# A change to a kernel

A Trainium2 kernel in Tile. Each change is traced through the code before it is run; then its result is given, and at the end why.

## The inputs

From the reference program:

~~~python
kernel_name = 'mk_sandwich_d1_jaxref_r4_0ae248'
_drawn_inputs = setup_inputs
def setup_inputs(seed: int=0):
    np.random.seed(seed)
    _w = jnp.asarray
    def _L0_attn_setup():
        import jax, jax.numpy as jnp
        import numpy as np
        B, S, D = (4, 512, 256)
        H, K = (16, 64)
        EPS = 0.001
        key = jax.random.key(seed)
        ks = jax.random.split(key, 11)
        s = 0.02
        return {'x': jax.random.normal(ks[0], (B, S, D), jnp.float32), 'Wq': jax.random.normal(ks[1], (D, H, K), jnp.float32) * s, 'bq': jnp.zeros((H, K), jnp.float32), 'Wk': jax.random.normal(ks[2], (D, H, K), jnp.float32) * s, 'bk': jnp.zeros((H, K), jnp.float32), 'Wv': jax.random.normal(ks[3], (D, H, K), jnp.float32) * s, 'bv': jnp.zeros((H, K), jnp.float32), 'Wo': jax.random.normal(ks[4], (H, K, D), jnp.float32) * s, 'bo': jnp.zeros((D,), jnp.float32), 'gamma': jnp.ones((D,), jnp.float32), 'beta': jnp.zeros((D,), jnp.float32)}
    _L0_attn_in = _L0_attn_setup()
    def _L0_ffn_setup():
        import jax, jax.numpy as jnp
        import numpy as np
        DIM = 256
        HIDDEN = 768
        SCALE = 1.0 / 127.0
        def _dequant(w_int, dtype):
            return w_int.astype(dtype) * jnp.asarray(SCALE, dtype)
        key = jax.random.key(seed)
        k_x, k_g, k_u, k_d = jax.random.split(key, 4)
        x = jax.random.normal(k_x, (4, 512, DIM), dtype=jnp.float32)
        w_gate = jax.random.randint(k_g, (HIDDEN, DIM), -127, 128, dtype=jnp.int32)
        w_up = jax.random.randint(k_u, (HIDDEN, DIM), -127, 128, dtype=jnp.int32)
        w_down = jax.random.randint(k_d, (DIM, HIDDEN), -127, 128, dtype=jnp.int32)
        return {'x': x, 'w_gate': w_gate, 'w_up': w_up, 'w_down': w_down}
    _L0_ffn_in = _L0_ffn_setup()
    _d = {'L0_attn_x': _L0_attn_in['x'], 'L0_attn_Wq': _L0_attn_in['Wq'], 'L0_attn_bq': _L0_attn_in['bq'], 'L0_attn_Wk': _L0_attn_in['Wk'], 'L0_attn_bk': _L0_attn_in['bk'], 'L0_attn_Wv': _L0_attn_in['Wv'], 'L0_attn_bv': _L0_attn_in['bv'], 'L0_attn_Wo': _L0_attn_in['Wo'], 'L0_attn_bo': _L0_attn_in['bo'], 'L0_attn_gamma': _L0_attn_in['gamma'], 'L0_attn_beta': _L0_attn_in['beta'], 'L0_ffn_w_gate': _L0_ffn_in['w_gate'], 'L0_ffn_w_up': _L0_ffn_in['w_up'], 'L0_ffn_w_down': _L0_ffn_in['w_down']}
    _x0 = _d['L0_attn_x']
    _d['L0_attn_x'] = jax.random.normal(jax.random.fold_in(jax.random.key(seed), 1), (2, 2048, 256), dtype=_x0.dtype)
    del _x0
    return _d
def setup_inputs(seed=0):
    import zlib
    import numpy as np
    out = dict(_drawn_inputs(seed))
    spreads = {'L0_attn_bq': (0.0, 0.8),
     'L0_attn_bk': (0.0, 2.0),
     'L0_attn_bv': (0.0, 0.349),
     'L0_attn_bo': (0.0, 0.1),
     'L0_attn_gamma': (1.0, 0.2),
     'L0_attn_beta': (0.0, 0.1)}
    factors = {'L0_attn_Wq': 8.0, 'L0_attn_Wk': 8.0, 'L0_attn_Wv': 8.0}
    for name, (base, spread) in spreads.items():
        noise = np.random.default_rng([zlib.crc32(name.encode()), seed]).standard_normal(out[name].shape)
        drawn = base * np.exp(spread * noise) if base else spread * noise
        out[name] = jnp.asarray(drawn.astype(out[name].dtype))
    for name, factor in factors.items():
        out[name] = (out[name] * factor).astype(out[name].dtype)
    return out
~~~

## The kernel

This version passes the check below.

~~~python
from contextlib import ExitStack
import concourse.bass as bass
import concourse.tile as tile
from concourse import mybir
from concourse.masks import make_identity
from concourse._compat import with_exitstack
F32 = mybir.dt.float32
F32R = mybir.dt.float32r
I32 = mybir.dt.int32
AF = mybir.ActivationFunctionType
ALU = mybir.AluOpType
AX = mybir.AxisListType
PSUM = bass.MemoryType.PSUM
P = 128
LN_EPS = 1e-5
ATTN_EPS = 1e-3
WSCALE = 1.0 / 127.0
@with_exitstack
def kernel_body(
    ctx: ExitStack,
    tc: tile.TileContext,
    x: bass.AP,
    Wq: bass.AP,
    bq: bass.AP,
    Wk: bass.AP,
    bk: bass.AP,
    Wv: bass.AP,
    bv: bass.AP,
    Wo: bass.AP,
    bo: bass.AP,
    gamma: bass.AP,
    beta: bass.AP,
    w_gate: bass.AP,
    w_up: bass.AP,
    w_down: bass.AP,
    out: bass.AP,
):
    nc = tc.nc
    B, S, D = x.shape
    H, K = Wq.shape[1:]
    HID = w_gate.shape[0]
    DC = D // P
    NT = S // P
    NP = H // 2
    QB = 512
    NQ = S // QB
    QT = QB // P
    HC = HID // P
    TB = 512
    TT = TB // P
    NC = S // TB
    QSCALE = float(K) ** -0.5
    assert K == 64 and DC == 2 and NT == 16 and NQ == 4 and NP % 2 == 0
    const = ctx.enter_context(tc.tile_pool(name="const", bufs=1))
    st = ctx.enter_context(tc.tile_pool(name="st", bufs=3))
    dram = ctx.enter_context(tc.tile_pool(name="dram", bufs=1, space=bass.MemoryType.DRAM))
    ident = const.tile([P, P], F32, name="ident")
    make_identity(nc, ident)
    ones = const.tile([P, K], F32, name="ones")
    nc.vector.memset(ones, 1.0)
    attn_dram = dram.tile([B, NC, P, TT, D], F32, name="attn_dram")
    x1_dram = dram.tile([B, NC, P, TT, D], F32, name="x1_dram")
    xT_dram = dram.tile([B, NC, P, 2, DC, TB], F32, name="xT_dram")
    wg_dram = dram.tile([P, 2, DC, HID], F32, name="wg_dram")
    wu_dram = dram.tile([P, 2, DC, HID], F32, name="wu_dram")
    wd_dram = dram.tile([P, 2, HC, D], F32, name="wd_dram")
    mvx = [const.tile([P, NT, 2], F32, name=f"mvx{b}") for b in range(B)]
    rsx = [const.tile([P, NT], F32, name=f"rsx{b}") for b in range(B)]
    def f32(t):
        return t.bitcast(F32)
    def ln_stats(src_tiles, mv, t0):
        for i, s in enumerate(src_tiles):
            bs = st.tile([P, 6], F32, tag="bs", name="bs")
            nc.vector.bn_stats(out=bs, in_=s)
            nc.vector.bn_aggr(out=mv[:, t0 + i, :], in_=bs)
    def ln_rstd(rs, var, n, eps):
        v = st.tile([P, n], F32, tag=f"nv{n}", name="nv")
        nc.vector.tensor_scalar(v, var, eps, None, ALU.add)
        g = st.tile([P, n], I32, tag=f"ng{n}", name="ng")
        nc.vector.tensor_scalar(g, v.bitcast(I32), -0.5, 1597463007.0, ALU.mult, ALU.add)
        h = st.tile([P, n], F32, tag=f"nh{n}", name="nh")
        nc.vector.tensor_scalar(h, v, -0.5, None, ALU.mult)
        y = g.bitcast(F32)
        for i in range(4):
            t = st.tile([P, n], F32, tag=f"nt{n}", name="nt")
            nc.vector.tensor_tensor(t, h, y, ALU.mult)
            t2 = st.tile([P, n], F32, tag=f"nu{n}", name="nu")
            nc.vector.tensor_tensor(t2, t, y, ALU.mult)
            d = rs if i == 3 else st.tile([P, n], F32, tag=f"ny{n}", name="ny")
            nc.vector.scalar_tensor_tensor(d, t2, 1.5, y, ALU.add, ALU.mult)
            y = d
    def ln_apply(dst, src, mean, rstd):
        nc.vector.tensor_scalar(dst, src, mean, rstd, ALU.subtract, ALU.mult)
    def x_like(ap, b, c):
        return ap[b, c * TB : (c + 1) * TB, :].rearrange("(t p) d -> p t d", p=P)
    def x_chunk(b, c):
        return x_like(x, b, c)
    def rows(ap, n):
        return ap.unsqueeze(1).to_broadcast([P, n, D])
    aw = ctx.enter_context(tc.tile_pool(name="aw", bufs=1))
    kp = ctx.enter_context(tc.tile_pool(name="kp", bufs=6))
    op = ctx.enter_context(tc.tile_pool(name="op", bufs=1))
    sp = ctx.enter_context(tc.tile_pool(name="sp", bufs=2))
    hd = ctx.enter_context(tc.tile_pool(name="hd", bufs=1))
    ps_m = ctx.enter_context(tc.tile_pool(name="ps_m", bufs=2, space=PSUM))
    def bank():
        return ps_m.tile([P, 512], F32, tag="m", name="misc")
    bo_bc = aw.tile([P, D], F32, name="bo_bc")
    nc.gpsimd.dma_start(out=bo_bc, in_=bo.partition_broadcast(P))
    gamma_bc = aw.tile([P, D], F32, name="gamma_bc")
    nc.gpsimd.dma_start(out=gamma_bc, in_=gamma.partition_broadcast(P))
    beta_bc = aw.tile([P, D], F32, name="beta_bc")
    nc.gpsimd.dma_start(out=beta_bc, in_=beta.partition_broadcast(P))
    bq_sb = aw.tile([P, NP], F32, name="bq_sb")
    nc.gpsimd.dma_start(out=bq_sb, in_=bq.rearrange("(g t) k -> (t k) g", t=2))
    bk_sb = aw.tile([P, NP], F32, name="bk_sb")
    nc.gpsimd.dma_start(out=bk_sb, in_=bk.rearrange("(g t) k -> (t k) g", t=2))
    xh = aw.tile([P, DC, S], F32R, tag="xh", name="xh")
    xl = aw.tile([P, DC, S], F32R, tag="xl", name="xl")
    acc = aw.tile([P, NT, D], F32, name="acc")
    wo, accs, raws, ctxs = {}, {}, {}, {}
    def split(dst, src):
        nc.scalar.copy(dst[:, 0], src)
        nc.vector.tensor_tensor(dst[:, 1], src, f32(dst[:, 0]), ALU.subtract)
    def sum_item(u):
        ps = bank()
        a = accs.pop(u)
        for e in range(2):
            nc.tensor.matmul(
                ps[e * K : (e + 1) * K, :], ones, a[:, e, :], start=True, stop=True
            )
        nc.vector.reciprocal(ps, ps)
        cx = op.tile([P, QB], F32, tag="cx", name="cx")
        nc.vector.tensor_tensor(cx, ps, raws.pop(u), ALU.mult)
        t = op.tile([P, 2, QB], F32R, tag="cs", name="cs")
        split(t, cx)
        ctxs[u] = t
    def wo_item(u, half):
        b, p, c = u
        t = ctxs[u]
        w = wo[b, p]
        ps = bank().rearrange("p (q d) -> p q d", q=2)
        for i in range(2):
            s = slice((2 * half + i) * P, (2 * half + i + 1) * P)
            for n, (ci, wi) in enumerate(((0, 0), (0, 1), (1, 0))):
                nc.tensor.matmul(
                    ps[:, i, :], t[:, ci, s], w[:, wi, :], start=n == 0, stop=n == 2
                )
        t0 = TT * c + 2 * half
        a = acc[:, t0 : t0 + 2, :]
        nc.vector.tensor_tensor(a, ps, a if p else rows(bo_bc, 2), ALU.add)
        if p == NP - 1:
            nc.sync.dma_start(
                out=attn_dram[b, c, :, 2 * half : 2 * half + 2, :],
                in_=a,
            )
        if half == 1:
            ctxs.pop(u)
    def head_jobs(b, j):
        c, half = j // 2, j % 2
        t0 = 2 * half
        h = {}
        def norm(dst, src, eps):
            mv = st.tile([P, 2, 2], F32, tag="mvh", name="mvh")
            ln_stats([src[:, i, :] for i in range(2)], mv, 0)
            rs = st.tile([P, 2], F32, tag="rsh", name="rsh")
            ln_rstd(rs, mv[:, :, 1], 2, eps)
            for i in range(2):
                ln_apply(dst[:, i, :], src[:, i, :], mv[:, i, 0:1], rs[:, i : i + 1])
        def j0():
            h["x"] = hd.tile([P, 2, D], F32, tag="hx", name="hx")
            nc.sync.dma_start(out=h["x"], in_=x_chunk(b, c)[:, t0 : t0 + 2, :])
            h["y"] = hd.tile([P, 2, D], F32, tag="hy", name="hy")
            nc.sync.dma_start(out=h["y"], in_=attn_dram[b, c, :, t0 : t0 + 2, :])
        def j1():
            h["l"] = hd.tile([P, 2, D], F32, tag="hl", name="hl")
            for i in range(2):
                k = c * TT + t0 + i
                ln_apply(
                    h["l"][:, i, :], h["x"][:, i, :], mvx[b][:, k, 0:1], rsx[b][:, k : k + 1]
                )
            nc.gpsimd.tensor_tensor(h["y"], h["y"], h["l"], ALU.add)
        def j2():
            a = hd.tile([P, 2, D], F32, tag="hl", name="ha")
            norm(a, h["y"], ATTN_EPS)
            nc.gpsimd.tensor_tensor(a, a, rows(gamma_bc, 2), ALU.mult)
            nc.gpsimd.tensor_tensor(a, a, rows(beta_bc, 2), ALU.add)
            h["a"] = a
        def j3():
            g = hd.tile([P, 2, D], F32, tag="hy", name="hg")
            norm(g, h["a"], LN_EPS)
            nc.gpsimd.tensor_tensor(h["x"], h["x"], g, ALU.add)
            nc.sync.dma_start(out=x1_dram[b, c, :, t0 : t0 + 2, :], in_=h["x"])
        def j4():
            h["n"] = hd.tile([P, 2, D], F32, tag="hl", name="hn")
            norm(h["n"], h["x"], LN_EPS)
        def j5():
            ps = bank()
            for dc in range(DC):
                for i in range(2):
                    nc.tensor.transpose(
                        ps[:, (2 * dc + i) * P : (2 * dc + i + 1) * P],
                        h["n"][:, i, dc * P : (dc + 1) * P],
                        ident,
                    )
            t = hd.tile([P, 2, 512], F32R, tag="ht", name="ht")
            split(t, ps)
            for w in range(2):
                nc.sync.dma_start(
                    out=xT_dram[b, c, :, w, :, t0 * P : (t0 + 2) * P],
                    in_=f32(t[:, w, :]).rearrange("p (d n) -> p d n", d=DC),
                )
        return [j0, j1, j2, j3, j4, j5]
    def prep_jobs():
        jobs = []
        def piece(w, dst, o, i0):
            src = hd.tile([P, 2 * P], I32, tag="wi", name="wi")
            nc.sync.dma_start(out=src, in_=w[o * P : (o + 1) * P, i0 * P : (i0 + 2) * P])
            f = hd.tile([P, 2 * P], F32, tag="wf", name="wf")
            nc.vector.tensor_copy(f, src)
            ps = bank()
            for i in range(2):
                nc.tensor.transpose(ps[:, i * P : (i + 1) * P], f[:, i * P : (i + 1) * P], ident)
            t = hd.tile([P, 2, 2 * P], F32R, tag="wt", name="wt")
            split(t, ps[:, : 2 * P])
            for k in range(2):
                nc.sync.dma_start(
                    out=dst[:, k, i0 : i0 + 2, o * P : (o + 1) * P],
                    in_=f32(t[:, k, :]).rearrange("p (i n) -> p i n", i=2),
                )
        for w, dst, no, ni in (
            (w_gate, wg_dram, HC, DC),
            (w_up, wu_dram, HC, DC),
            (w_down, wd_dram, DC, HC),
        ):
            for o in range(no):
                for i0 in range(0, ni, 2):
                    jobs.append(lambda w=w, dst=dst, o=o, i0=i0: piece(w, dst, o, i0))
        return jobs
    fwt = {}
    def load_ffn(which):
        if which < 2:
            t = aw.tile([P, 2, DC, HID], F32R, tag=("xh", "xl")[which], name=f"fw{which}")
            nc.sync.dma_start(out=f32(t), in_=(wg_dram, wu_dram)[which])
        else:
            i = 2 * (which - 2)
            t = kp.tile([P, 2, 2, D], F32R, tag="T1", name=f"fw{which}")
            nc.sync.dma_start(out=f32(t), in_=wd_dram[:, :, i : i + 2, :])
        fwt[which] = t
    units = [(b, p, c) for b in range(B) for p in range(NP) for c in range(NQ)]
    last = units[-1]
    with ExitStack() as actx:
        bw = actx.enter_context(tc.tile_pool(name="bw", bufs=1))
        wp = actx.enter_context(tc.tile_pool(name="wp", bufs=2))
        xcp = actx.enter_context(tc.tile_pool(name="xcp", bufs=1))
        qp = actx.enter_context(tc.tile_pool(name="qp", bufs=2))
        vp = actx.enter_context(tc.tile_pool(name="vp", bufs=5))
        natp = actx.enter_context(tc.tile_pool(name="natp", bufs=1))
        ptp = actx.enter_context(tc.tile_pool(name="ptp", bufs=5))
        ps_s = actx.enter_context(tc.tile_pool(name="ps_s", bufs=3, space=PSUM))
        ps_t = actx.enter_context(tc.tile_pool(name="ps_t", bufs=2, space=PSUM))
        ps_pv = actx.enter_context(tc.tile_pool(name="ps_pv", bufs=1, space=PSUM))
        bv_bc = bw.tile([P, H * K], F32, name="bv_bc")
        nc.gpsimd.dma_start(
            out=bv_bc, in_=bv.rearrange("h k -> (h k)").partition_broadcast(P)
        )
        T2 = []
        for i in range(2):
            t = bw.tile([K + 1, 2, TB], F32R, name=f"T2_{i}")
            nc.vector.memset(f32(t[K : K + 1, :, :]), 1.0)
            T2.append(t)
        wqk, wv, T1, QA, QBt, V, nm, pts, pvs = ({} for _ in range(9))
        def raw_w():
            return wp.tile([P, 512], F32, tag="raw", name="raw_w", bufs=1)
        def load_wqk(b, p):
            r = raw_w().rearrange("p (i c n) -> p i c n", i=2, c=DC)
            for i, w in enumerate((Wq, Wk)):
                nc.sync.dma_start(
                    out=r[:, i].rearrange("p c (h k) -> p c h k", k=K),
                    in_=w[:, 2 * p : 2 * p + 2, :].rearrange("(c p) h k -> p c h k", p=P),
                )
            t = wp.tile([P, 2, 2, DC, P], F32R, tag="wqk", name="wqk")
            split(t, r)
            wqk[b, p] = t
        def load_wv(b, pg):
            r = raw_w().rearrange("p (c n) -> p c n", c=DC)
            nc.sync.dma_start(
                out=r.rearrange("p c (h k) -> p c h k", k=K),
                in_=Wv[:, 4 * pg : 4 * pg + 4, :].rearrange("(c p) h k -> p c h k", p=P),
            )
            t = wp.tile([P, 2, DC, 4 * K], F32R, tag="wv", name="wv", bufs=1)
            split(t, r)
            wv[b, pg] = t
        def load_wo(b, p):
            r = raw_w()[:, :D]
            nc.sync.dma_start(
                out=r, in_=Wo[2 * p : 2 * p + 2].rearrange("t k d -> (t k) d")
            )
            t = op.tile([P, 2, D], F32R, tag="wo", name="wo", bufs=2)
            split(t, r)
            wo[b, p] = t
        def x_load(b, c):
            t = xcp.tile([P, TT, D], F32, tag="xc", name="xc")
            nc.sync.dma_start(out=t, in_=x_chunk(b, c))
            return t
        def x_stats(b, c, t):
            ln_stats([t[:, i, :] for i in range(TT)], mvx[b], c * TT)
            ln_rstd(
                rsx[b][:, c * TT : (c + 1) * TT], mvx[b][:, c * TT : (c + 1) * TT, 1], TT, LN_EPS
            )
        def x_norm(b, c, t):
            for i in range(TT):
                k = c * TT + i
                nc.gpsimd.tensor_scalar(
                    t[:, i, :], t[:, i, :], mvx[b][:, k, 0:1], rsx[b][:, k : k + 1],
                    ALU.subtract, ALU.mult,
                )
        def x_item(c, dc, t):
            ps = bank()
            for i in range(TT):
                nc.tensor.transpose(
                    ps[:, i * P : (i + 1) * P], t[:, i, dc * P : (dc + 1) * P], ident
                )
            s = slice(c * TB, (c + 1) * TB)
            nc.scalar.copy(xh[:, dc, s], ps)
            nc.vector.tensor_tensor(xl[:, dc, s], ps, f32(xh[:, dc, s]), ALU.subtract)
        def proj(w, i, c):
            ps = bank()
            s = slice(c * TB, (c + 1) * TB)
            n = 0
            for dc in range(DC):
                for wi, xx in ((0, xh), (0, xl), (1, xh)):
                    nc.tensor.matmul(
                        ps, w[:, wi, i, dc, :], xx[:, dc, s], start=n == 0, stop=n == 5
                    )
                    n += 1
            return ps
        def nat(ps, bias):
            h = natp.tile([P, TB], F32R, tag="nath", name="nath")
            nc.scalar.activation(h, ps, AF.Identity, bias=bias)
            l = natp.tile([P, TB], F32R, tag="natl", name="natl")
            nc.vector.scalar_tensor_tensor(l, ps, bias, f32(h), ALU.add, ALU.subtract)
            return h, l
        def k_item(b, p, c):
            t = kp.tile([P, 2, TB], F32R, tag="T1", name="T1")
            h, l = nat(proj(wqk[b, p], 1, c), bk_sb[:, p : p + 1])
            for e in range(2):
                r = slice(e * K, (e + 1) * K)
                nc.sync.dma_start(out=f32(t[0:K, e, :]), in_=f32(h[r, :]))
                nc.sync.dma_start(out=f32(t[K:P, e, :]), in_=f32(l[r, :]))
            T1[b, p, c] = t
        def t2_copy(u, j):
            nc.sync.dma_start(out=f32(T2[j % 2][0:K, :, :]), in_=f32(T1[u[0], u[1], j][0:K, :, :]))
        def q_item(b, p, c):
            h, l = nat(proj(wqk[b, p], 0, c), bq_sb[:, p : p + 1])
            a = qp.tile([P, 2, QB], F32R, tag="QA", name="QA")
            t = qp.tile([K + 1, 2, QB], F32R, tag="QB", name="QB")
            for e in range(2):
                r = slice(e * K, (e + 1) * K)
                nc.sync.dma_start(out=f32(a[0:K, e, :]), in_=f32(h[r, :]))
                nc.sync.dma_start(out=f32(a[K:P, e, :]), in_=f32(h[r, :]))
                nc.sync.dma_start(out=f32(t[0:K, e, :]), in_=f32(l[r, :]))
            QA[b, p, c], QBt[b, p, c] = a, t
        def v_item(b, pg, vi):
            c = vi // 2
            if vi % 2 == 0:
                V[b, pg, c] = vp.tile([P, 4, 4 * K], F32, tag="v", name="v")
            ps = bank().rearrange("p (t n) -> p t n", t=2)
            for j in range(2):
                s = slice((2 * vi + j) * P, (2 * vi + j + 1) * P)
                n = 0
                for dc in range(DC):
                    for xx, wi in ((xh, 0), (xh, 1), (xl, 0)):
                        nc.tensor.matmul(
                            ps[:, j, :], xx[:, dc, s], wv[b, pg][:, wi, dc, :],
                            start=n == 0, stop=n == 5,
                        )
                        n += 1
            t0 = (2 * vi) % 4
            nc.vector.tensor_tensor(
                V[b, pg, c][:, t0 : t0 + 2, :],
                ps,
                bv_bc[:, pg * 4 * K : (pg + 1) * 4 * K].unsqueeze(1).to_broadcast([P, 2, 4 * K]),
                ALU.add,
            )
        def max_piece(u, i):
            b, p, c = u
            if i == 0:
                nm[u] = sp.tile([P, 2, QT, 4], F32, tag="nm", name="nm")
            kc, e, qt = i // 8, (i // 4) % 2, i % 4
            s = ps_s.tile([P, 512], F32, tag="s", name="s")
            nc.tensor.matmul(
                s,
                QA[u][:, e, qt * P : (qt + 1) * P],
                T1[b, p, kc][:, e, :],
                start=True,
                stop=True,
            )
            nc.vector.tensor_reduce(nm[u][:, e, qt, kc : kc + 1], s, AX.X, ALU.max, negate=True)
        def m_item(u):
            n8 = sp.tile([P, 2 * QT], F32, tag="n8", name="n8")
            nc.vector.tensor_reduce(
                n8, nm.pop(u).rearrange("p e q c -> p (e q) c"), AX.X, ALU.min
            )
            for e in range(2):
                ps = bank()
                for qt in range(QT):
                    j = e * QT + qt
                    nc.tensor.transpose(ps[0:1, qt * P : (qt + 1) * P], n8[:, j : j + 1], ident)
                nc.scalar.copy(QBt[u][K : K + 1, e, :], ps[0:1, :])
        def scores(u, kt):
            b, p, c = u
            pt = ptp.tile([P, 2, QB], F32, tag="pt", name="pt")
            j = kt // 4
            s = slice((kt % 4) * P, (kt % 4 + 1) * P)
            for e in range(2):
                ps = ps_t.tile([P, QB], F32, tag="t", name="t")
                nc.tensor.matmul(ps, T1[b, p, j][:, e, s], QA[u][:, e, :], start=True, stop=False)
                nc.tensor.matmul(ps, T2[j % 2][:, e, s], QBt[u][:, e, :], start=False, stop=True)
                nc.scalar.activation(pt[:, e, :], ps, AF.Exp, scale=QSCALE)
            pts[u, kt] = pt
            if kt == 1:
                accs[u] = sp.tile([P, 2, QB], F32, tag="acc", name="accs")
                nc.gpsimd.tensor_tensor(accs[u], pts[u, 0], pt, ALU.add)
            elif kt > 1:
                nc.gpsimd.tensor_tensor(accs[u], accs[u], pt, ALU.add)
        def pv(u, kt):
            b, p, c = u
            if kt == 0:
                pvs[u] = ps_pv.tile([P, QB], F32, tag="pv", name="pv")
            pt = pts.pop((u, kt))
            v = V[b, p // 2, kt // 4]
            for e in range(2):
                n = (p % 2) * 2 * K + e * K
                nc.tensor.matmul(
                    pvs[u][e * K : (e + 1) * K, :],
                    v[:, kt % 4, n : n + K],
                    pt[:, e, :],
                    start=kt == 0,
                    stop=kt == NT - 1,
                )
            if kt == NT - 1:
                raws[u] = op.tile([P, QB], F32, tag="raw", name="raw")
                nc.scalar.copy(raws[u], pvs.pop(u))
        prep = prep_jobs()
        def items(g):
            b, p, c = units[g]
            at = {}
            def put(step, f, *a):
                at.setdefault(step, []).append(lambda: f(*a))
            for j in range(1, NC):
                put(4 * j - 3, t2_copy, units[g], j)
            if g > 0:
                put(2, sum_item, units[g - 1])
                put(4, wo_item, units[g - 1], 0)
                put(5, wo_item, units[g - 1], 1)
            if g + 1 < len(units):
                put(0, q_item, *units[g + 1])
                put(13, t2_copy, units[g + 1], 0)
                put(14, m_item, units[g + 1])
            if b == 0 and 2 <= g and prep:
                put(11, prep.pop(0))
            if b == 1 and 2 <= p and c < 2 and (p - 2) * 2 + c < 2 * NC:
                for s, f in zip((1, 3, 6, 9, 12, 15), head_jobs(0, (p - 2) * 2 + c)):
                    put(s, f)
            left = len(units) - g
            if left <= 2:
                steps = ((1, 2, 3, 4, 5, 7), (8, 9, 10, 11, 12, 14))
                for i in range(2):
                    for s, f in zip(steps[i], head_jobs(1, 2 * (2 - left) + i)):
                        put(s, f)
            if left == 2:
                for i in range(4):
                    put(2 + 2 * i, load_ffn, i)
            if left == 1:
                put(6, load_ffn, 4)
            if b == 0 and p in (1, 2):
                j = (p - 1) * NQ + c
                if j < NC:
                    put(4, lambda j=j: x_stats(1, j, x_load(1, j)))
            nb, npair = (b, p + 1) if p + 1 < NP else (b + 1, 0)
            if nb == B:
                return at
            if c == 0:
                put(1, load_wo, nb, npair)
                put(2, load_wqk, nb, npair)
            if nb == b:
                k = {0: {}, 1: {7: 0}, 2: {7: 1}, 3: {5: 2, 9: 3}}[c]
                vsteps = {0: (12,), 1: (12,), 2: (), 3: (5, 6, 9, 10, 13, 14)}
            else:
                if c in (1, 2):
                    for j in ((0, 1, 2), (3,))[c - 1]:
                        tiles = {}
                        def norm(j=j, tiles=tiles):
                            tiles[0] = x_load(nb, j)
                            x_norm(nb, j, tiles[0])
                        put((1, 5, 9, 1)[j], norm)
                        for dc in range(DC):
                            put(
                                (4, 8, 12, 4)[j] + dc,
                                lambda j=j, dc=dc, tiles=tiles: x_item(j, dc, tiles[0]),
                            )
                k = {0: {}, 1: {}, 2: {7: 0, 10: 1}, 3: {5: 2, 9: 3}}[c]
                vsteps = {0: (), 1: (), 2: (12, 13), 3: (5, 6, 9, 10, 13, 14)}
            for s, j in k.items():
                put(s, k_item, nb, npair, j)
            if npair % 2 == 0:
                if c == 0:
                    put(3, load_wv, nb, npair // 2)
                done = sum(len(vsteps[i]) for i in range(c))
                for j, s in enumerate(vsteps[c]):
                    put(s, v_item, nb, npair // 2, done + j)
            return at
        npieces = [0] * NT
        for i in range(32):
            npieces[3 + i * 11 // 32] += 1
        first = units[0]
        load_wqk(0, 0)
        for c in range(NC):
            t = x_load(0, c)
            x_stats(0, c, t)
            x_norm(0, c, t)
            for dc in range(DC):
                x_item(c, dc, t)
            if c == 0:
                q_item(*first)
                load_wv(0, 0)
                load_wo(0, 0)
            k_item(0, 0, c)
            if c == 0:
                t2_copy(first, 0)
            if c > 0:
                for i in range(8):
                    max_piece(first, 8 * (c - 1) + i)
                v_item(0, 0, 2 * c - 2)
                v_item(0, 0, 2 * c - 1)
        for i in range(24, 32):
            max_piece(first, i)
        m_item(first)
        v_item(0, 0, 6)
        v_item(0, 0, 7)
        for g, u in enumerate(units):
            at = items(g)
            done = 0
            for kt in range(NT):
                scores(u, kt)
                if g + 1 < len(units):
                    for _ in range(npieces[kt]):
                        max_piece(units[g + 1], done)
                        done += 1
                for f in at.get(kt, []):
                    f()
                if kt % 2 == 0:
                    w = u if kt else (units[g - 1] if g else None)
                    if w is not None:
                        for k in ((kt - 2) % NT, (kt - 1) % NT):
                            pv(w, k)
        pv(last, NT - 2)
        pv(last, NT - 1)
    fs = ctx.enter_context(tc.tile_pool(name="fs", bufs=2))
    fh = ctx.enter_context(tc.tile_pool(name="fh", bufs=10))
    ps_g = ctx.enter_context(tc.tile_pool(name="ps_g", bufs=2, space=PSUM))
    ps_f = ctx.enter_context(tc.tile_pool(name="ps_f", bufs=2, space=PSUM))
    chunks = [(b, c) for b in range(B) for c in range(NC)]
    xTs, hTs, x1s = {}, {}, {}
    def ffn_load(ch):
        b, c = chunks[ch]
        t = fs.tile([P, 2, DC, TB], F32R, tag="xT", name="xT")
        nc.sync.dma_start(out=f32(t), in_=xT_dram[b, c])
        xTs[ch] = t
        t = fs.tile([P, TT, D], F32, tag="x1", name="x1")
        nc.sync.dma_start(out=t, in_=x1_dram[b, c])
        x1s[ch] = t
    def gate_up(ch, hc):
        xT = xTs[ch]
        gp = ps_g.tile([P, TB], F32, tag="g", name="gp")
        up = ps_g.tile([P, TB], F32, tag="u", name="up")
        for ps, w in ((gp, fwt[0]), (up, fwt[1])):
            n = 0
            for dc in range(DC):
                for wi, xi in ((0, 0), (0, 1), (1, 0)):
                    nc.tensor.matmul(
                        ps,
                        w[:, wi, dc, hc * P : (hc + 1) * P],
                        xT[:, xi, dc, :],
                        start=n == 0,
                        stop=n == 5,
                    )
                    n += 1
        sg = fs.tile([P, TB], F32, tag="sg", name="sg")
        nc.scalar.activation(sg, gp, AF.Sigmoid, scale=WSCALE)
        gs = fs.tile([P, TB], F32, tag="gs", name="gs")
        nc.vector.scalar_tensor_tensor(gs, gp, WSCALE, sg, ALU.mult, ALU.mult)
        hf = fs.tile([P, TB], F32, tag="hf", name="hf")
        nc.vector.scalar_tensor_tensor(hf, up, WSCALE * WSCALE, gs, ALU.mult, ALU.mult)
        t = fh.tile([P, 2, TB], F32R, tag="hT", name="hT")
        split(t, hf)
        hTs[ch, hc] = t
    def down(ch, g):
        b, c = chunks[ch]
        fp = ps_f.tile([P, 2, D], F32, tag="f", name="fp")
        for i in range(2):
            s = slice((2 * g + i) * P, (2 * g + i + 1) * P)
            n = 0
            for hc in range(HC):
                for hi, wi in ((0, 0), (0, 1), (1, 0)):
                    nc.tensor.matmul(
                        fp[:, i, :],
                        hTs[ch, hc][:, hi, s],
                        fwt[2 + hc // 2][:, wi, hc % 2, :],
                        start=n == 0,
                        stop=n == 3 * HC - 1,
                    )
                    n += 1
        mv = st.tile([P, 2, 2], F32, tag="mvo", name="mvo")
        ln_stats([fp[:, i, :] for i in range(2)], mv, 0)
        rs = st.tile([P, 2], F32, tag="rso", name="rso")
        ln_rstd(rs, mv[:, :, 1], 2, LN_EPS)
        o = fs.tile([P, 2, D], F32, tag="o", name="o")
        for i in range(2):
            ln_apply(o[:, i, :], fp[:, i, :], mv[:, i, 0:1], rs[:, i : i + 1])
        eng = nc.vector if ch == len(chunks) - 1 else nc.gpsimd
        eng.tensor_tensor(o, o, x1s[ch][:, 2 * g : 2 * g + 2, :], ALU.add)
        nc.sync.dma_start(
            out=x_like(out, b, c)[:, 2 * g : 2 * g + 2, :], in_=o
        )
    rest = [lambda: sum_item(last), None, lambda: wo_item(last, 0), lambda: wo_item(last, 1)]
    for j in range(4, 8):
        for f in head_jobs(1, j):
            rest += [f]
    work = []
    for ch in range(len(chunks)):
        for hc in range(HC):
            work.append((gate_up, ch, hc))
            if ch > 0 and hc == 1:
                work += [(down, ch - 1, g) for g in range(TT // 2)]
    work += [(down, len(chunks) - 1, g) for g in range(TT // 2)]
    ffn_load(0)
    for f, ch, i in work:
        f(ch, i)
        if f is gate_up:
            if i == 2 and ch + 1 < len(chunks):
                ffn_load(ch + 1)
            if rest:
                job = rest.pop(0)
                if job:
                    job()
_INS = [
    "L0_attn_x",
    "L0_attn_Wq",
    "L0_attn_bq",
    "L0_attn_Wk",
    "L0_attn_bk",
    "L0_attn_Wv",
    "L0_attn_bv",
    "L0_attn_Wo",
    "L0_attn_bo",
    "L0_attn_gamma",
    "L0_attn_beta",
    "L0_ffn_w_gate",
    "L0_ffn_w_up",
    "L0_ffn_w_down",
]
_OUTS = [((2, 2048, 256), "float32")]
def kernel(**inputs):
    import numpy as _np
    import concourse.bacc as _bacc
    import concourse.tile as _tile
    from concourse import mybir as _mybir
    from concourse.bass_utils import run_bass_kernel_spmd as _run
    nc = _bacc.Bacc("TRN2", target_bir_lowering=False, num_devices=1)
    arrays, args = {}, []
    for name in _INS:
        a = _np.ascontiguousarray(inputs[name])
        arrays[f"in_{name}_dram"] = a
        args.append(
            nc.dram_tensor(
                f"in_{name}_dram", a.shape, _mybir.dt.from_np(a.dtype), kind="ExternalInput"
            ).ap()
        )
    for i, (shape, dtype) in enumerate(_OUTS):
        dt = _mybir.dt.from_np(_np.dtype(dtype))
        args.append(nc.dram_tensor(f"out_{i}_dram", shape, dt, kind="ExternalOutput").ap())
    with _tile.TileContext(nc) as tc:
        kernel_body(tc, *args)
    r = _run(nc, [arrays], core_ids=[0])
    got = tuple(r.results[0][f"out_{i}_dram"] for i in range(len(_OUTS)))
    return got[0]
~~~

## The check

Each version is built for the chip and then run in the instruction-level simulator with its race detector on. The run must end, and the outputs must be finite and agree with the reference within bounds. A version can fail by a data race, a semaphore race, a deadlock, NaN or inf, wrong values, a read of memory that it has not written, or a refusal by the build. The simulator fills memory that was never written with NaN and refuses most reads of bytes that still belong to an earlier tile. Tile gives a tile its slot at its first write; tiles of one tag take their slots in the order in which the code first writes them, while other ready work may be reordered; a deadlock over slots is found when the kernel is built.

## Change 1, to the kernel above

~~~diff
--- before.py
+++ after.py
@@ -66,6 +66,7 @@
     wd_dram = dram.tile([P, 2, HC, D], F32, name="wd_dram")
     mvx = [const.tile([P, NT, 2], F32, name=f"mvx{b}") for b in range(B)]
     rsx = [const.tile([P, NT], F32, name=f"rsx{b}") for b in range(B)]
+    nbx = [const.tile([P, NT], F32, name=f"nbx{b}") for b in range(B)]
     def f32(t):
         return t.bitcast(F32)
     def ln_stats(src_tiles, mv, t0):
@@ -73,7 +74,8 @@
             bs = st.tile([P, 6], F32, tag="bs", name="bs")
             nc.vector.bn_stats(out=bs, in_=s)
             nc.vector.bn_aggr(out=mv[:, t0 + i, :], in_=bs)
-    def ln_rstd(rs, var, n, eps):
+    def ln_rstd(rs, nb, mv, n, eps):
+        var = mv[:, :, 1]
         v = st.tile([P, n], F32, tag=f"nv{n}", name="nv")
         nc.vector.tensor_scalar(v, var, eps, None, ALU.add)
         g = st.tile([P, n], I32, tag=f"ng{n}", name="ng")
@@ -81,16 +83,17 @@
         h = st.tile([P, n], F32, tag=f"nh{n}", name="nh")
         nc.vector.tensor_scalar(h, v, -0.5, None, ALU.mult)
         y = g.bitcast(F32)
-        for i in range(4):
+        for i in range(3):
             t = st.tile([P, n], F32, tag=f"nt{n}", name="nt")
             nc.vector.tensor_tensor(t, h, y, ALU.mult)
             t2 = st.tile([P, n], F32, tag=f"nu{n}", name="nu")
             nc.vector.tensor_tensor(t2, t, y, ALU.mult)
-            d = rs if i == 3 else st.tile([P, n], F32, tag=f"ny{n}", name="ny")
+            d = rs if i == 2 else st.tile([P, n], F32, tag=f"ny{n}", name="ny")
             nc.vector.scalar_tensor_tensor(d, t2, 1.5, y, ALU.add, ALU.mult)
             y = d
-    def ln_apply(dst, src, mean, rstd):
-        nc.vector.tensor_scalar(dst, src, mean, rstd, ALU.subtract, ALU.mult)
+        nc.vector.scalar_tensor_tensor(nb, mv[:, :, 0], -1.0, rs, ALU.mult, ALU.mult)
+    def ln_apply(dst, src, rstd, nbias):
+        nc.scalar.activation(dst, src, AF.Identity, bias=nbias, scale=rstd)
     def x_like(ap, b, c):
         return ap[b, c * TB : (c + 1) * TB, :].rearrange("(t p) d -> p t d", p=P)
     def x_chunk(b, c):
@@ -156,6 +159,8 @@
             )
         if half == 1:
             ctxs.pop(u)
+    def wide(name):
+        return hd.tile([P, 2, 512], F32, tag="ht", name=name)
     def head_jobs(b, j):
         c, half = j // 2, j % 2
         t0 = 2 * half
@@ -164,9 +169,10 @@
             mv = st.tile([P, 2, 2], F32, tag="mvh", name="mvh")
             ln_stats([src[:, i, :] for i in range(2)], mv, 0)
             rs = st.tile([P, 2], F32, tag="rsh", name="rsh")
-            ln_rstd(rs, mv[:, :, 1], 2, eps)
+            nb = st.tile([P, 2], F32, tag="nbh", name="nbh")
+            ln_rstd(rs, nb, mv, 2, eps)
             for i in range(2):
-                ln_apply(dst[:, i, :], src[:, i, :], mv[:, i, 0:1], rs[:, i : i + 1])
+                ln_apply(dst[:, i, :], src[:, i, :], rs[:, i : i + 1], nb[:, i : i + 1])
         def j0():
             h["x"] = hd.tile([P, 2, D], F32, tag="hx", name="hx")
             nc.sync.dma_start(out=h["x"], in_=x_chunk(b, c)[:, t0 : t0 + 2, :])
@@ -177,7 +183,7 @@
             for i in range(2):
                 k = c * TT + t0 + i
                 ln_apply(
-                    h["l"][:, i, :], h["x"][:, i, :], mvx[b][:, k, 0:1], rsx[b][:, k : k + 1]
+                    h["l"][:, i, :], h["x"][:, i, :], rsx[b][:, k : k + 1], nbx[b][:, k : k + 1]
                 )
             nc.gpsimd.tensor_tensor(h["y"], h["y"], h["l"], ALU.add)
         def j2():
@@ -203,7 +209,7 @@
                         h["n"][:, i, dc * P : (dc + 1) * P],
                         ident,
                     )
-            t = hd.tile([P, 2, 512], F32R, tag="ht", name="ht")
+            t = wide("ht").bitcast(F32R)
             split(t, ps)
             for w in range(2):
                 nc.sync.dma_start(
@@ -214,14 +220,14 @@
     def prep_jobs():
         jobs = []
         def piece(w, dst, o, i0):
-            src = hd.tile([P, 2 * P], I32, tag="wi", name="wi")
+            src = hd.tile([P, 2, D], F32, tag="hx", name="wi")[:, 0, :].bitcast(I32)
             nc.sync.dma_start(out=src, in_=w[o * P : (o + 1) * P, i0 * P : (i0 + 2) * P])
-            f = hd.tile([P, 2 * P], F32, tag="wf", name="wf")
+            f = hd.tile([P, 2, D], F32, tag="hy", name="wf")[:, 0, :]
             nc.vector.tensor_copy(f, src)
             ps = bank()
             for i in range(2):
                 nc.tensor.transpose(ps[:, i * P : (i + 1) * P], f[:, i * P : (i + 1) * P], ident)
-            t = hd.tile([P, 2, 2 * P], F32R, tag="wt", name="wt")
+            t = wide("wt").bitcast(F32R)[:, :, : 2 * P]
             split(t, ps[:, : 2 * P])
             for k in range(2):
                 nc.sync.dma_start(
@@ -252,11 +258,10 @@
     with ExitStack() as actx:
         bw = actx.enter_context(tc.tile_pool(name="bw", bufs=1))
         wp = actx.enter_context(tc.tile_pool(name="wp", bufs=2))
-        xcp = actx.enter_context(tc.tile_pool(name="xcp", bufs=1))
         qp = actx.enter_context(tc.tile_pool(name="qp", bufs=2))
         vp = actx.enter_context(tc.tile_pool(name="vp", bufs=5))
         natp = actx.enter_context(tc.tile_pool(name="natp", bufs=1))
-        ptp = actx.enter_context(tc.tile_pool(name="ptp", bufs=5))
+        ptp = actx.enter_context(tc.tile_pool(name="ptp", bufs=7))
         ps_s = actx.enter_context(tc.tile_pool(name="ps_s", bufs=3, space=PSUM))
         ps_t = actx.enter_context(tc.tile_pool(name="ps_t", bufs=2, space=PSUM))
         ps_pv = actx.enter_context(tc.tile_pool(name="ps_pv", bufs=1, space=PSUM))
@@ -269,7 +274,7 @@
             t = bw.tile([K + 1, 2, TB], F32R, name=f"T2_{i}")
             nc.vector.memset(f32(t[K : K + 1, :, :]), 1.0)
             T2.append(t)
-        wqk, wv, T1, QA, QBt, V, nm, pts, pvs = ({} for _ in range(9))
+        wqk, wv, T1, QA, QBt, V, nm, pts, pvs, qn = ({} for _ in range(10))
         def raw_w():
             return wp.tile([P, 512], F32, tag="raw", name="raw_w", bufs=1)
         def load_wqk(b, p):
@@ -300,21 +305,17 @@
             split(t, r)
             wo[b, p] = t
         def x_load(b, c):
-            t = xcp.tile([P, TT, D], F32, tag="xc", name="xc")
+            t = wide("xc").rearrange("p a (b d) -> p (a b) d", d=D)
             nc.sync.dma_start(out=t, in_=x_chunk(b, c))
             return t
         def x_stats(b, c, t):
             ln_stats([t[:, i, :] for i in range(TT)], mvx[b], c * TT)
-            ln_rstd(
-                rsx[b][:, c * TT : (c + 1) * TT], mvx[b][:, c * TT : (c + 1) * TT, 1], TT, LN_EPS
-            )
+            k = slice(c * TT, (c + 1) * TT)
+            ln_rstd(rsx[b][:, k], nbx[b][:, k], mvx[b][:, k, :], TT, LN_EPS)
         def x_norm(b, c, t):
             for i in range(TT):
                 k = c * TT + i
-                nc.gpsimd.tensor_scalar(
-                    t[:, i, :], t[:, i, :], mvx[b][:, k, 0:1], rsx[b][:, k : k + 1],
-                    ALU.subtract, ALU.mult,
-                )
+                ln_apply(t[:, i, :], t[:, i, :], rsx[b][:, k : k + 1], nbx[b][:, k : k + 1])
         def x_item(c, dc, t):
             ps = bank()
             for i in range(TT):
@@ -335,10 +336,10 @@
                     )
                     n += 1
             return ps
-        def nat(ps, bias):
-            h = natp.tile([P, TB], F32R, tag="nath", name="nath")
+        def nat(ps, bias, q=""):
+            h = natp.tile([P, TB], F32R, tag="nath" + q, name="nath")
             nc.scalar.activation(h, ps, AF.Identity, bias=bias)
-            l = natp.tile([P, TB], F32R, tag="natl", name="natl")
+            l = natp.tile([P, TB], F32R, tag="natl" + q, name="natl")
             nc.vector.scalar_tensor_tensor(l, ps, bias, f32(h), ALU.add, ALU.subtract)
             return h, l
         def k_item(b, p, c):
@@ -351,8 +352,10 @@
             T1[b, p, c] = t
         def t2_copy(u, j):
             nc.sync.dma_start(out=f32(T2[j % 2][0:K, :, :]), in_=f32(T1[u[0], u[1], j][0:K, :, :]))
+        def q_proj(b, p, c):
+            qn[b, p, c] = nat(proj(wqk[b, p], 0, c), bq_sb[:, p : p + 1], "q")
         def q_item(b, p, c):
-            h, l = nat(proj(wqk[b, p], 0, c), bq_sb[:, p : p + 1])
+            h, l = qn.pop((b, p, c))
             a = qp.tile([P, 2, QB], F32R, tag="QA", name="QA")
             t = qp.tile([K + 1, 2, QB], F32R, tag="QB", name="QB")
             for e in range(2):
@@ -450,14 +453,19 @@
                 at.setdefault(step, []).append(lambda: f(*a))
             for j in range(1, NC):
                 put(4 * j - 3, t2_copy, units[g], j)
+            if g == 0:
+                for i in range(8):
+                    put(2 * i, v_item, 0, 0, i)
             if g > 0:
-                put(2, sum_item, units[g - 1])
-                put(4, wo_item, units[g - 1], 0)
-                put(5, wo_item, units[g - 1], 1)
+                put(3, sum_item, units[g - 1])
+                put(5, wo_item, units[g - 1], 0)
+                put(6, wo_item, units[g - 1], 1)
             if g + 1 < len(units):
                 put(0, q_item, *units[g + 1])
                 put(13, t2_copy, units[g + 1], 0)
                 put(14, m_item, units[g + 1])
+            if g + 2 < len(units):
+                put(13, q_proj, *units[g + 2])
             if b == 0 and 2 <= g and prep:
                 put(11, prep.pop(0))
             if b == 1 and 2 <= p and c < 2 and (p - 2) * 2 + c < 2 * NC:
@@ -486,7 +494,7 @@
                 put(2, load_wqk, nb, npair)
             if nb == b:
                 k = {0: {}, 1: {7: 0}, 2: {7: 1}, 3: {5: 2, 9: 3}}[c]
-                vsteps = {0: (12,), 1: (12,), 2: (), 3: (5, 6, 9, 10, 13, 14)}
+                vsteps = {0: (12,), 1: (12,), 2: (), 3: (6, 7, 10, 11, 14, 15)}
             else:
                 if c in (1, 2):
                     for j in ((0, 1, 2), (3,))[c - 1]:
@@ -501,7 +509,7 @@
                                 lambda j=j, dc=dc, tiles=tiles: x_item(j, dc, tiles[0]),
                             )
                 k = {0: {}, 1: {}, 2: {7: 0, 10: 1}, 3: {5: 2, 9: 3}}[c]
-                vsteps = {0: (), 1: (), 2: (12, 13), 3: (5, 6, 9, 10, 13, 14)}
+                vsteps = {0: (), 1: (), 2: (12, 13), 3: (6, 7, 10, 11, 14, 15)}
             for s, j in k.items():
                 put(s, k_item, nb, npair, j)
             if npair % 2 == 0:
@@ -513,32 +521,30 @@
             return at
         npieces = [0] * NT
         for i in range(32):
-            npieces[3 + i * 11 // 32] += 1
+            npieces[1 + i * 13 // 32] += 1
         first = units[0]
-        load_wqk(0, 0)
+        xs = [acc[:, c * TT : (c + 1) * TT, :] for c in range(NC)]
         for c in range(NC):
-            t = x_load(0, c)
-            x_stats(0, c, t)
-            x_norm(0, c, t)
+            nc.sync.dma_start(out=xs[c], in_=x_chunk(0, c))
+            if c == 0:
+                load_wqk(0, 0)
+        for c in range(NC):
+            x_stats(0, c, xs[c])
+            x_norm(0, c, xs[c])
             for dc in range(DC):
-                x_item(c, dc, t)
+                x_item(c, dc, xs[c])
             if c == 0:
+                q_proj(*first)
                 q_item(*first)
-                load_wv(0, 0)
-                load_wo(0, 0)
             k_item(0, 0, c)
             if c == 0:
                 t2_copy(first, 0)
-            if c > 0:
-                for i in range(8):
-                    max_piece(first, 8 * (c - 1) + i)
-                v_item(0, 0, 2 * c - 2)
-                v_item(0, 0, 2 * c - 1)
-        for i in range(24, 32):
-            max_piece(first, i)
+            for i in range(8):
+                max_piece(first, 8 * c + i)
+        load_wv(0, 0)
+        load_wo(0, 0)
         m_item(first)
-        v_item(0, 0, 6)
-        v_item(0, 0, 7)
+        q_proj(*units[1])
         for g, u in enumerate(units):
             at = items(g)
             done = 0
@@ -550,13 +556,13 @@
                         done += 1
                 for f in at.get(kt, []):
                     f()
-                if kt % 2 == 0:
-                    w = u if kt else (units[g - 1] if g else None)
+                if kt % 4 == 1:
+                    w = u if kt > 1 else (units[g - 1] if g else None)
                     if w is not None:
-                        for k in ((kt - 2) % NT, (kt - 1) % NT):
-                            pv(w, k)
-        pv(last, NT - 2)
-        pv(last, NT - 1)
+                        for k in range(4):
+                            pv(w, (kt - 5 + k) % NT)
+        for k in range(NT - 4, NT):
+            pv(last, k)
     fs = ctx.enter_context(tc.tile_pool(name="fs", bufs=2))
     fh = ctx.enter_context(tc.tile_pool(name="fh", bufs=10))
     ps_g = ctx.enter_context(tc.tile_pool(name="ps_g", bufs=2, space=PSUM))
@@ -594,7 +600,8 @@
         hf = fs.tile([P, TB], F32, tag="hf", name="hf")
         nc.vector.scalar_tensor_tensor(hf, up, WSCALE * WSCALE, gs, ALU.mult, ALU.mult)
         t = fh.tile([P, 2, TB], F32R, tag="hT", name="hT")
-        split(t, hf)
+        nc.scalar.copy(t[:, 0], hf)
+        nc.gpsimd.tensor_tensor(t[:, 1], hf, f32(t[:, 0]), ALU.subtract)
         hTs[ch, hc] = t
     def down(ch, g):
         b, c = chunks[ch]
@@ -615,10 +622,11 @@
         mv = st.tile([P, 2, 2], F32, tag="mvo", name="mvo")
         ln_stats([fp[:, i, :] for i in range(2)], mv, 0)
         rs = st.tile([P, 2], F32, tag="rso", name="rso")
-        ln_rstd(rs, mv[:, :, 1], 2, LN_EPS)
+        nb = st.tile([P, 2], F32, tag="nbo", name="nbo")
+        ln_rstd(rs, nb, mv, 2, LN_EPS)
         o = fs.tile([P, 2, D], F32, tag="o", name="o")
         for i in range(2):
-            ln_apply(o[:, i, :], fp[:, i, :], mv[:, i, 0:1], rs[:, i : i + 1])
+            ln_apply(o[:, i, :], fp[:, i, :], rs[:, i : i + 1], nb[:, i : i + 1])
         eng = nc.vector if ch == len(chunks) - 1 else nc.gpsimd
         eng.tensor_tensor(o, o, x1s[ch][:, 2 * g : 2 * g + 2, :], ALU.add)
         nc.sync.dma_start(
~~~

### Trace

1. The diff, in order:
   - Adds `nbx` (const, 64 B per batch); `ln_rstd` takes `mv`, runs 3 Newton trips and writes `nb`; `ln_apply` moves to ScalarE as Identity with pointer scale and bias.
   - `wide()` makes an F32 tile of tag `ht`, used by j5, `piece` and `x_load`; `piece` also takes `hx` and `hy`; tags `wi`, `wf`, `wt` and pool `xcp` go.
   - `ptp` grows from 5 to 7 bufs.
   - `q_item` splits into `q_proj` (tags `nathq`, `natlq`) and the DMAs.
   - `v_item` of unit 0 moves into the loop; sum/wo move to steps 3, 5, 6; late `vsteps` move by one; `npieces` spans 1 to 13.
   - The prologue loads x into `acc`; `pv` runs four at a time at `kt % 4 == 1`.
   - The low half of `hT` moves to GpSimd; `down` adds tag `nbo`.

2. LN arithmetic. `nb` is `(mv[:, :, 0] * -1.0) * rs`, so Identity gives `x*rstd - mean*rstd`, equal to the old form. `d = rs if i == 2` matches `range(3)`. A starting error near 3.4% becomes about 1.7e-3, then 5e-6, then fp32 rounding. In `x_stats`, `mvx[b][:, k, :]` is [P,4,2] and its variance is [P,4], matching `rs` and `nb`. Every `ln_apply` call passes rstd then nbias, as the definition reads. ScalarE may read the PSUM `fp` and write SBUF, and the Trainium skill's ScalarE page allows scale and bias as [128,1] pointers. The values hold.

3. Who writes `nbx[1]`? `x_stats(1, j, ...)` runs at g=4..7, step 4. The first reader is `x_norm(1, 0)` at g=29. For batch 0 the prologue calls `x_stats` directly before `x_norm`. Written first in both.

4. Can `ht` with one buffer be asked for while a later reader still holds it? There are 6+6+6 = 18 `piece` jobs, at g=2..19, step 11. `x_load(1,j)` at g=4..7, step 4, is consumed by `x_stats` at once. At g=29, j=0 loads at step 1 with `x_item` at 4 and 5; j=1 is put at step 5 after that `x_item`, and read at 8 and 9; j=2 loads at 9 after it and is read at 12, 13. j=3 uses g=30, steps 1, 4, 5. `prep` is empty by then, and head jobs begin at g=40. No lifetimes nest. `hx` and `hy` in `piece` likewise end before g=40.

5. Shapes of the views. `wide` is [P,2,512]; `"p a (b d) -> p (a b) d"` has strides 512 and 256, which merge to [P,4,256]. `[:, 0, :].bitcast(I32)` is [P,256], as the DMA source. `wt` sliced to 256 columns matches `ps[:, : 2*P]`; its DMA halves each read 256 written columns.

6. `acc` as x storage: the four DMAs cover tiles 0..15. `x_item` reads them in the prologue. The first `wo_item` write comes at g=1, step 5, and with p=0 it adds `rows(bo_bc, 2)`, not old `acc`. Tile orders the write after the transposes. No stale x enters the sum.

7. `q_proj`: is the pair tile single-buffered safely? Order is proj(0), item(0), proj(1); at g=0, item(1) at step 0 and proj(2) at step 13; at g=1 item(2) at step 0. The last is proj(63) at g=61, item(63) at g=62. Each pop finds its key. For a new pair, proj comes at c=2, while `load_wqk` ran at c=0. At the batch change, (0,7,2) is projected at g=28 and (0,7,3) at g=29; batch 1 overwrites chunk 2 at g=29 step 12 and chunk 3 at g=30 step 4. (1,0,0) is projected at g=30 step 13, after chunk 0 was replaced at g=29. `load_ffn(0)` takes tag `xh` at g=62, after the last proj. It closes.

8. `max_piece`: i=0 falls on step 1, i=16 on step 7, i=24 on step 10, i=31 on step 13. `k_item` chunk 2 is at step 5 and chunk 3 at step 9; `q_item` is at step 0; `m_item` at 14. In the prologue chunk c pieces follow `k_item(0,0,c)`. Every T1 exists before its read.

9. `pv` batches. kt=1 takes 12..15 of the previous unit; kt=5 takes 0..3; kt=13 takes 8..11; the tail takes 12..15 of `last`. Most live `pt` tiles: 12,13,14,15,0,1, six of seven. `raws` is written at kt=1, `sum_item` reads it at 3, and `wo_item` follows at 5 and 6. `pvs` of the next unit starts at kt=5, after the copy at kt=1.

10. V slots and order. At g=0 `v_item` i runs at step 2i: chunk 0 by step 2, read at 5; chunk 1 by 6, read at 9; chunk 2 by 10, read at 13; chunk 3 by 14, read at next kt=1. With 5 slots, at c=3 new chunk 1 is written at 6 after old chunk 0 is read at 5; 10 follows 9; 14 follows 13. The shift by one closes what the old step 5 would have left open.

11. `wo` has two slots. At c=0, `load_wo` of pair p+1 at step 1 wants the slot of p-1, whose readers are now at steps 5 and 6. It also holds `raw`, so `load_wqk` (step 2) and `load_wv` (step 3) wait. Does anything in steps 3..6 need them? `sum_item` uses `cx`, `cs` and accs; `wo_item` uses wo[p-1]. The first users of the new weights are at step 12 or in c=1. Other ready work may pass the waiting split, so there is no cycle. T1 at c=3: chunk 2 at step 5 takes the slot last read at kt=3; chunk 3 at 9, the one last read at kt=7.

12. Space in the attention phase, bytes per partition: const 1280; st 19 tags x 3 x 32 = 1824; aw 52288; kp 24576; op 12288; sp 8512; hd 10240; bw 12288; wp 14336; qp 16384; vp 20480; natp 8192; ptp 28672. The sum is 211360. The Trainium skill's SBUF page gives about 208 KiB, leaving about 1,500. In the FFN phase: 111008 + fs 40960 + fh 40960 = 192928. It fits, narrowly; PSUM pools are unchanged.

13. FFN: the GpSimd subtract reads `hf` and `f32(t[:, 0])` and writes `t[:, 1]`, all SBUF, so the PSUM ban is not touched. The F32R output view gives the same rounded kind as before. `fh` holds at most 6+2 = 8 of 10 before `down` releases. Head jobs for c=0 at g=62 read `attn_dram` written at g=61; c=1 at g=63 reads what g=62 wrote.

14. No fault was found. The riskiest new access is the shared single `ht` slot at the batch change, closed by `prep` running out at g=19 and by the put order at steps 5 and 9. The remaining doubt is the space margin of about 1,500 bytes. The forecast is a pass.

Verdict before the run: it passes the check (chance of passing: 85 in 100).

### Result

The version passed the check.

## Why change 1 passed

A near version read memory that it had not written, or went out of bounds:

~~~text
RuntimeError: Attempt to read data for sbuf tensor QB_26097 (id: 2570) accessed memory that's potentially conflicting with
  - QB_25387 (line 360, id: 2518)
~~~

From that version to this one:

~~~diff
--- before.py
+++ after.py
@@ -463,8 +463,8 @@
             if g + 1 < len(units):
                 put(0, q_item, *units[g + 1])
+                put(13, t2_copy, units[g + 1], 0)
+                put(14, m_item, units[g + 1])
             if g + 2 < len(units):
                 put(13, q_proj, *units[g + 2])
-                put(13, t2_copy, units[g + 1], 0)
-                put(14, m_item, units[g + 1])
             if b == 0 and 2 <= g and prep:
                 put(11, prep.pop(0))
~~~

The place that could most easily break is the last handover, from g=62 to unit 63 (`units` holds 2*8*4 = 64). `q_item` fills only rows 0 to 63 of QB, by `t[0:K, e, :]`. Row 64 is written only by `m_item`, in `nc.scalar.copy(QBt[u][K : K + 1, e, :], ps[0:1, :])`. `scores` then reads all 65 rows as `QBt[u][:, e, :]`.

Here `put(14, m_item, units[g + 1])` stands under `if g + 1 < len(units)`, so it still runs at g=62 (63 < 64). The new `q_proj` alone has the guard `if g + 2 < len(units)`, because it looks two units ahead.

The near version put `t2_copy` and `m_item` under the g+2 guard. At g=62 that is 64 < 64, false, so both vanish while `q_item` still runs. With two QB slots, row 64 still belongs to an earlier tile. The message shows this: a read of QB_26097 conflicts with QB_25387, likely the tiles of units 63 and 61. The skipped `t2_copy` would also leave chunk 2 instead of chunk 0 in T2[0]. That effect was not run separately.

The deciding rule, refusal of bytes that belong to an earlier tile, comes from the simulator and its message. The guard count comes from the code.

On a chip. No chip run of this version is shown, and a pass in the simulator leaves that open.

The trace in hindsight. The forecast was right. Step 7 comes nearest to the deciding place: its "The last is proj(63) at g=61, item(63) at g=62" recounts correctly. Step 8 has "`m_item` at 14". Neither tests the guard over `m_item` and `t2_copy` at g=62 or names the writer of QB row 64, so this risk was left open. Step 14 ranks the `ht` slot first instead. The sums of steps 12 and 9 recount: 211360 bytes, and six live `pt` tiles of seven. The pass settles the doubt over the space margin of about 1,500 bytes for the build, and also the slot question of step 11, which leaned on other ready work passing the waiting split.

To carry over. When a pipelining change adds a two-ahead guard beside a one-ahead guard, evaluate both at the last indices. Check that each writer of a partly filled tile, here row K of QB, still runs for the last unit.
